# A change to a kernel

A Trainium2 kernel in raw Bass. Each change is traced through the code before it is run; then its result is given, and at the end why.

## The inputs

The reference program's inputs, by name, type and shape:

~~~text
x: float32 [8, 128, 256]
ctx_2048: float32 [8, 128, 256]
g_xattn: float32 [2]
g_ffn: float32 [2]
L0_xattn_ssm_kernel: float32 [16, 256]
L0_xattn_D: float32 [16]
L0_ffn_base_W: float32 [256, 256]
L0_ffn_router_W: float32 [32, 256]
L0_ffn_A: float32 [64, 256]
L0_ffn_B: float32 [256, 64]
L0_ffn_biases: float32 [64]
L1_xattn_wq: float32 [256, 256]
L1_xattn_bq: float32 [256]
L1_xattn_wkv: float32 [512, 256]
L1_xattn_bkv: float32 [512]
L1_xattn_wp: float32 [256, 256]
L1_xattn_bp: float32 [256]
L1_ffn_gate: float32 [8, 256]
L1_ffn_expert_bias: float32 [8]
L1_ffn_w1: float32 [8, 128, 256]
L1_ffn_w2: float32 [8, 256, 128]
L1_ffn_w3: float32 [8, 128, 256]
L1_ffn_shared_w1: float32 [128, 256]
L1_ffn_shared_w2: float32 [256, 128]
L1_ffn_shared_w3: float32 [128, 256]
~~~

## The kernel

This version passes the check below. Parts that the changes do not touch are left out, as marked.

~~~python
from contextlib import ExitStack
import concourse.bass as bass
from concourse import mybir
F32 = mybir.dt.float32
BF16 = mybir.dt.bfloat16
ALU = mybir.AluOpType
ACT = mybir.ActivationFunctionType
AX = mybir.AxisListType
P = 128
VW = 32
NB = 8
DM = 256
NH0, HD0 = 16, 8
NL = DM // P
NH1, HD1 = 16, 16
NR, RP, TOPK = 64, 2, 8
NE, HID = 8, 128
GT = 4
NG = NB // GT
# ... lines 20 to 24 left out
GONE = -3.0e38
FULL = 3.0e38
NS = 14
D_AT, BIAS_AT = 0, NH0
# ... lines 29 to 32 left out
ROWS = G_AT + 4
class Steps:
    def __init__(self, eng, sem):
        self.eng, self.sem, self.n = eng, sem, 0
    def mark(self, ins):
        ins.then_inc(self.sem, 1)
        self.n += 1
    def wait(self):
        self.eng.wait_ge(self.sem, self.n)
def build(nc, x, ctxr, kpad, consts, rows, cols, wff, bt, wkv, wqp, gate, w1, w3, w2, sw1, sw3, sw2, out):
    with ExitStack() as ctx:
        def sb(name, shape, dt=F32):
            return ctx.enter_context(nc.sbuf_tensor(name, shape, dt))
        def sem(name):
            return ctx.enter_context(nc.semaphore(name))
        PS = ctx.enter_context(nc.psum_tensor("PS", [P, 8, 512], F32))
        X = sb("X", [P, NB, DM])
        CT = sb("CT", [P, NL, NB, P])
# ... lines 51 to 54 left out
        CON = sb("CON", [P, 2 * P + 8])
        ROW = sb("ROW", [P, ROWS])
# ... lines 57 to 59 left out
        WKV = sb("WKV", [P, NL, 2 * DM])
        WQP = sb("WQP", [P, 4, DM])
        IDB = sb("IDB", [P, P], BF16)
        TG = sb("TG", [P, 4])
        MV = sb("MV", [P, NB, 2])
        ST6 = sb("ST6", [P, NB, 6])
# ... lines 66 to 71 left out
        SWPB = sb("SWPB", [P, DM])
        BPG = sb("BPG", [P, DM])
        ONES = sb("ONES", [P, P])
        SM = sb("SM", [P, 512])
        I = CON[:, 0:P]
# ... lines 77 to 92 left out
        FE = t(2 * 32).rearrange("p (a n) -> p a n", a=2)
        FE1 = t(2 * 32).rearrange("p (a n) -> p a n", a=2)
        FS = t(2 * 32).rearrange("p (a n) -> p a n", a=2)
        FL = t(2 * NR).rearrange("p (a n) -> p a n", a=2)
        FR = t(2 * NR).rearrange("p (a n) -> p a n", a=2)
        FSP = t(2 * NR).rearrange("p (a n) -> p a n", a=2)
        FM8 = t(2 * 8).rearrange("p (a n) -> p a n", a=2)
        FSUM = t(2)
        FRS = t(2)
        FMG = t(2 * NR).rearrange("p (a n) -> p a n", a=2)
# ... lines 103 to 106 left out
        W1 = t(NL * NE * HID, BF16).rearrange("p (k e n) -> p k e n", k=NL, e=NE)
        W3 = t(NL * NE * HID, BF16).rearrange("p (k e n) -> p k e n", k=NL, e=NE)
        W2 = t(NE * DM, BF16).rearrange("p (e n) -> p e n", e=NE)
        SW1 = t(NL * HID).rearrange("p (k n) -> p k n", k=NL)
        SW3 = t(NL * HID).rearrange("p (k n) -> p k n", k=NL)
        SW2 = t(DM)
        GW = t(NL * NE).rearrange("p (k n) -> p k n", k=NL)
        HST = t(512)
        XPB = t(NB * DM).rearrange("p (b d) -> p b d", b=NB)
        t = carve(R2)
        WQI = t(4 * DM, BF16).rearrange("p (w k n) -> p w k n", w=2, k=NL)
# ... lines 118 to 130 left out
        AQ = t(2 * DM, BF16).rearrange("p (a d) -> p a d", a=2)
        AQT = t(2 * DM, BF16).rearrange("p (a k n) -> p a k n", a=2, k=NL)
        AQH = t(2 * DM).rearrange("p (a c n) -> p a c n", a=2, c=2)
# ... lines 134 to 142 left out
        XBT = t(2 * NL * 512, BF16).rearrange("p (a k n) -> p a k n", a=2, k=NL)
        Q0 = t(2 * DM).rearrange("p (a d) -> p a d", a=2)
        Y = t(2 * DM).rearrange("p (a d) -> p a d", a=2)
# ... lines 146 to 149 left out
        MZT = t2(NG * NL * 512).rearrange("p (g k n) -> p g k n", g=NG, k=NL)
        HS = t(2 * 512).rearrange("p (a n) -> p a n", a=2)
        HT = t(2 * 512, BF16).rearrange("p (a n) -> p a n", a=2)
        AM, AS, AR = SM[:, 0:8], SM[:, 8:16], SM[:, 16:24]
# ... lines 154 to 178 left out
        wev = sem("wev")
        swp = sem("swp")
        ktr, kev = sem("ktr"), sem("kev")
        vtr, vev = sem("vtr"), sem("vev")
        isum = sem("isum")
        x1 = sem("x1")
        f_ln, f_rs, f_z = sem("f_ln"), sem("f_rs"), sem("f_z")
        f_tr, f_zt, f_mm = sem("f_tr"), sem("f_zt"), sem("f_mm")
        f_ex, f_rt, f_mt, f_me, f_lo, x2 = (sem("f_ex"), sem("f_rt"), sem("f_mt"), sem("f_me"), sem("f_lo"),
                                            sem("x2"))
        ones_s = sem("ones_s")
        v_ones = sem("v_ones")
        xpb = sem("xpb")
        a_ln, a_rs, a_z, a_zq = sem("a_ln"), sem("a_rs"), sem("a_z"), sem("a_zq")
        a_tr, a_zt, a_mm, a_q0, a_qt, a_q = (sem("a_tr"), sem("a_zt"), sem("a_mm"), sem("a_q0"), sem("a_qt"),
                                             sem("a_q"))
        a_s, a_mx, a_sub, a_et, a_ex, a_pv = (sem("a_s"), sem("a_mx"), sem("a_sub"), sem("a_et"), sem("a_ex"),
                                              sem("a_pv"))
        o_pe, o_nt = sem("o_pe"), sem("o_nt")
        o_n, o_q, o_tr, o_ev, o_mm, o_y, x3 = (sem("o_n"), sem("o_q"), sem("o_tr"), sem("o_ev"), sem("o_mm"),
                                               sem("o_y"), sem("x3"))
        m_ln, m_rs, m_z, m_tr, m_zt, m_gl, m_ge, m_gt = (sem("m_ln"), sem("m_rs"), sem("m_z"), sem("m_tr"),
                                                         sem("m_zt"), sem("m_gl"), sem("m_ge"), sem("m_gt"))
        e_xb, e_tr, e_td, e_h, e_si, e_ht, e_acc = (sem("e_xb"), sem("e_tr"), sem("e_td"), sem("e_h"),
# ... lines 203 to 208 stand in the diff
        MGT = 2 * GT + 4
        block = ctx.enter_context(nc.Block())
        def pool_has(h):
            return h % 2 == 1 and h < 13
        def dve_sums(n):
            return n % 4 == 3
        def products(eng, a, h):
            k = CT[:, a, :, HD0 * h:HD0 * h + HD0]
# ... lines 217 to 224 stand in the diff
            for n in range(len(TC) - 1):
                lo, hi = TC[n], TC[n + 1]
                src = bass.AP(kpad.tensor, lo * 384, [[1, P], [384, hi - lo], [1, 2 * P]])
                sp.dma_start(T[:, lo:hi, :], src).then_inc(L["k%d" % n], 16)
            sp.dma_start(WKV[:, :, :], wkv).then_inc(L["wkv"], 16)
# ... lines 230 to 232 left out
            for name, dst, src in (("gate", GW, gate), ("sw1", SW1, sw1), ("sw3", SW3, sw3)):
                sp.dma_start(dst, src).then_inc(L[name], 16)
            sp.dma_start(SW2, sw2).then_inc(L["sw2"], 16)
            for b in range(NB):
                sp.wait_ge(x4, b + 1)
                sp.dma_start(out[b], X[:, b, :]).then_inc(stored, 16)
            sp.wait_ge(stored, 16 * NB)
        @block.gpsimd
        def _(pool):
            nc.gpsimd.memset(ONES[:, :], 1.0).then_inc(ones_s, 1)
# ... lines 243 to 245 left out
            def sums(n):
# ... lines 247 to 253 left out
                nc.gpsimd.tensor_tensor(SUM[:, n % 2, :, n // 2, :], A2[:, m % 2, :, 0, :], A2[:, m % 2, :, 1, :],
                                        ALU.add).then_inc(sum_p, 1)
# ... lines 256 to 265 left out
            for name, dst, src in (("w1", W1, w1), ("w3", W3, w3), ("w2", W2, w2)):
                pool.dma_start(dst, src).then_inc(L[name], 16)
            pool.wait_ge(prep, PREP)
            def block_keys(b):
                if b == 0:
# ... lines 271 to 279 stand in the diff
            def bias_rows(b):
                pool.wait_ge(x2, b + 1)
                nc.gpsimd.tensor_tensor(XPB[:, b, :], X[:, b, :], BPG[:, :], ALU.add).then_inc(xpb, 1)
            def finish(b):
                pool.wait_ge(o_y, b + 1)
                nc.gpsimd.tensor_tensor(Y[:, b % 2, :], Y[:, b % 2, :], SWPB[:, :], ALU.mult).then_inc(o_sc, 1)
                pool.wait_ge(o_sc, b + 1)
                nc.gpsimd.tensor_tensor(X[:, b, :], Y[:, b % 2, :], XPB[:, b, :], ALU.add).then_inc(x3, 1)
            def expert_rows(u):
                g, e = divmod(u, NE)
                pool.wait_ge(m_gt, MGT * (g + 1))
                if u >= 2:
                    pool.wait_ge(e_tr, u - 1)
                for j in range(GT):
                    b = GT * g + j
# ... lines 295 to 312 stand in the diff
        def _(act):
            act.dma_start(X[:, :, :], x).then_inc(L["x"], 16)
            act.dma_start(CON[:, :], consts).then_inc(L["con"], 16)
            act.dma_start(ROW[:, :], rows.to_broadcast([P, ROWS])).then_inc(L["row"], 16)
# ... lines 317 to 319 left out
            nc.scalar.activation(TG[:, :], ROW[:, G_AT:G_AT + 4], ACT.Tanh).then_inc(gates, 1)
            nc.scalar.preload_act_table_set("natural_log_exp_and_others")
            act.wait_ge(ones_s, 2)
            def rstd(sem_in, count, lo, hi, done, base):
# ... lines 324 to 327 left out
                nc.scalar.activation(RS[:, lo:hi], LNV[:, lo:hi], ACT.Exp, scale=-0.5).then_inc(done, 1)
# ... lines 329 to 339 left out
            def keys_out(u):
                g, c = divmod(u, 2)
                act.wait_ge(ktr, u + 1)
                nc.scalar.activation(KT[:, c, GT * g:GT * g + GT, :],
                                     PS[:, 4, :].rearrange("p (b m) -> p b m", b=GT),
                                     ACT.Identity, bias=COL[:, 2 + c:3 + c]).then_inc(kev, 1)
# ... lines 346 to 352 left out
            def f_exp(b):
                act.wait_ge(f_mm, b + 1)
                nc.scalar.activation(FE[:, b % 2, :], PS[:, 6 + b % 2, 0:32], ACT.Exp, scale=-1.0
                                     ).then_inc(f_ex, 1)
            def f_mev(b):
                act.wait_ge(f_mt, b + 1)
                nc.scalar.activation(FMT[0:NR, b % 2, :], PS[0:NR, 2 + b % 2, 0:P], ACT.Copy, scale=LORA
                                     ).then_inc(f_me, 1)
            def a_rstd(b):
                rstd(a_ln, 2 * (b + 1), b, b + 1, a_rs, 2 * b)
            def a_zq_(b):
                act.wait_ge(a_z, 5 * (b + 1))
                nc.scalar.activation(AQ[:, b % 2, :], AT_[:, b % 2, :], ACT.Copy, bias=-ROUND).then_inc(a_zq, 1)
# ... lines 366 to 380 stand in the diff
                nc.scalar.activation(ET[:, b % 2, 4 * k:4 * k + 4, :],
                                     PS[:, 4 + k % 2, :].rearrange("p (h n) -> p h n", h=4), ACT.Exp
                                     ).then_inc(a_ex, 1)
# ... lines 384 to 386 left out
            def o_q_(b):
                act.wait_ge(o_n, 6 * (b + 1))
                nc.scalar.activation(OQ[:, b % 2, :], OT_[:, b % 2, :], ACT.Copy, bias=-ROUND).then_inc(o_q, 1)
            def o_y_(b):
                act.wait_ge(o_mm, b + 1)
                if b >= 2:
                    act.wait_ge(x3, b - 1)
                nc.scalar.activation(Y[:, b % 2, :], PS[:, 6, P:P + DM], ACT.Copy, scale=OS[:, b:b + 1]
                                     ).then_inc(o_y, 1)
# ... lines 396 to 400 left out
            def m_rstd(b):
                rstd(m_ln, 2 * (b + 1), b, b + 1, m_rs, 2 * b)
            def m_zt_(b):
                act.wait_ge(m_tr, b + 1)
                nc.scalar.copy(MZT[:, b // GT, :, P * (b % GT):P * (b % GT) + P],
                               PS[:, 6, 0:DM].rearrange("p (k n) -> p k n", k=NL)).then_inc(m_zt, 1)
            def m_ge_(g):
                act.wait_ge(m_gl, g + 1)
                if g >= 1:
# ... lines 410 to 439 stand in the diff
                if s >= 1:
                    a_exp(s - 1, 0)
                if s >= 5:
                    m_rstd(s - 5)
# ... lines 444 to 462 left out
                if s + 3 < NB:
                    a_zq_(s + 3)
                if s >= 5:
                    m_zt_(s - 5)
            m_ge_(0)
            for b in range(NB - 2, NB):
                m_rstd(b - 2)
                o_q_(b)
# ... lines 471 to 488 stand in the diff
            st = Steps(dve, ln0)
            st_z = Steps(dve, z0)
            def toeplitz(h):
                if h in TC:
                    dve.wait_ge(L["k%d" % TC.index(h)], 16)
                V_.scalar_tensor_tensor(T[:, h, 0:P], J, ROW[:, D_AT + h:D_AT + h + 1], T[:, h, 0:P],
                                        ALU.mult, ALU.add).then_inc(toep, 1)
# ... lines 496 to 575 left out
            def values_out(b):
                if b == 0:
                    dve.wait_ge(v_ones, 2)
                dve.wait_ge(vtr, b + 1)
                V_.tensor_tensor(V[:, b, :, 0:16], PS[:, 5, 0:DM].rearrange("p (h d) -> p h d", h=NH1),
                                 ROW[:, BV_AT:BV_AT + DM].rearrange("p (h d) -> p h d", h=NH1), ALU.add
                                 ).then_inc(vev, 1)
            def stats(b, s):
                s.mark(V_.bn_stats(ST6[:, b, :], X[:, b, :]))
                s.wait()
                s.mark(V_.bn_aggr(MV[:, b, :], ST6[:, b, :]))
            s_ln, s_rt, s_z = Steps(dve, f_ln), Steps(dve, f_rt), Steps(dve, f_z)
# ... lines 588 to 623 stand in the diff
                                        ALU.add).then_inc(x2, 1)
            s_al, s_az, s_on = Steps(dve, a_ln), Steps(dve, a_z), Steps(dve, o_n)
            def a_stats(b, k):
                if k == 0:
                    dve.wait_ge(x2, b + 1)
                    s_al.mark(V_.bn_stats(ST6[:, b, :], X[:, b, :]))
                else:
                    s_al.wait()
                    s_al.mark(V_.bn_aggr(MV[:, b, :], ST6[:, b, :]))
            def a_quant(b, k):
                a, s = b % 2, s_az
                s.wait()
# ... lines 636 to 661 left out
            def o_norm(b, k):
                a, s = b % 2, s_on
                o = PS[:, 7, :].rearrange("p (h d) -> p h d", h=NH1)
                s.wait()
# ... lines 666 to 675 left out
                elif k == 4:
                    s.mark(V_.reciprocal(OR[:, b:b + 1], OS[:, b:b + 1]))
                else:
                    if b >= 2:
                        dve.wait_ge(o_q, b - 1)
                    s.mark(V_.tensor_scalar(OT_[:, a, :], O[:, a, :], OR[:, b:b + 1], ROUND, ALU.mult, ALU.add))
# ... lines 682 to 688 stand in the diff
                    s_ml.mark(V_.bn_aggr(MV[:, b, :], ST6[:, b, :]))
            def m_rows(b):
                dve.wait_ge(m_rs, 2 * (b + 1))
                V_.tensor_scalar(MX[:, b, :], X[:, b, :], MV[:, b, 0:1], RS[:, b:b + 1], ALU.subtract, ALU.mult
                                 ).then_inc(m_z, 1)
            def m_gates(g):
# ... lines 695 to 697 left out
                s.wait()
                s.mark(V_.reciprocal(GS[:, :, :], GE1[:, :, :]))
                s.wait()
                s.mark(V_.tensor_tensor(GL[:, :, 0:NE], GS[:, :, :],
                                        ROW[:, EB_AT:EB_AT + NE].unsqueeze(1).to_broadcast([P, GT, NE]), ALU.add))
                s.wait()
                for j in range(GT):
                    s.mark(V_.max(GM[:, j, :], GL[:, j, :]))
                s.wait()
                for j in range(GT):
                    s.mark(V_.match_replace(GR[:, j, :], GM[:, j, :], GL[:, j, :], GONE))
# ... lines 709 to 749 stand in the diff
                if norm:
                    o_norm(s - 2, 1)
                if now:
                    a_max(s, 1)
                if norm:
# ... lines 755 to 769 left out
                if new:
                    a_quant(s + 3, 2)
                if moe:
                    m_stats(s - 4, 0)
                if new:
                    a_quant(s + 3, 3)
                if moe:
# ... lines 777 to 810 stand in the diff
                        b = GT * g + j
                        V_.scalar_tensor_tensor(X[:, b, :], PS[:, j // 2, DM * (j % 2):DM * (j % 2) + DM],
                                                TG[:, 3:4], X[:, b, :], ALU.mult, ALU.add).then_inc(x4, 1)
        @block.tensor
        def _(pe):
            M = nc.tensor.matmul
            TR = nc.tensor.transpose
# ... lines 818 to 825 left out
            def convolve(h):
# ... lines 827 to 832 left out
                M(PS[:, (2 * h) % 4, :], T[:, h, 0:P], KV[:, 0, h, :], start=True, stop=True).then_inc(conv, 1)
                M(PS[:, (2 * h + 1) % 4, :], T[:, h, P:2 * P], KV[:, 0, h, :], start=True, stop=False)
                M(PS[:, (2 * h + 1) % 4, :], T[:, h, 0:P], KV[:, 1, h, :], start=False, stop=True).then_inc(conv, 1)
            pe.wait_ge(L["con"], 16)
            convolve(0)
            convolve(1)
            q_transposes()
# ... lines 840 to 855 stand in the diff
                else:
                    pe.wait_ge(v_dg, 3)
                for k in range(NL):
                    ins = M(PS[:, 5, 0:DM], CT[:, k, b, :], WKV[:, k, DM:2 * DM],
                            start=(k == 0), stop=(k == NL - 1))
                ins.then_inc(vtr, 1)
# ... lines 862 to 869 left out
            pe.wait_ge(v_dg, 2)
            pe.wait_ge(ones_s, 1)
# ... lines 872 to 874 left out
            def turn_sums(b):
                if b == 0:
                    pe.wait_ge(sum_d, sum(dve_sums(n) for n in range(2 * NH0)))
                    pe.wait_ge(sum_p, sum(not dve_sums(n) for n in range(2 * NH0)))
                    pe.wait_ge(prod, 2 * NH0)
                if b >= 2:
                    pe.wait_ge(x1, b - 1)
                for a in range(NL):
                    ins = TR(PS[:, b % 2, P * a:P * a + P], SUM[:, a, b, :, :].rearrange("p h j -> p (h j)"), I)
                ins.then_inc(isum, 1)
            def f_transpose(b):
                pe.wait_ge(f_z, b + 1)
                if b >= 2:
                    pe.wait_ge(f_me, b - 1)
                for k in range(NL):
                    ins = TR(PS[:, 2 + b % 2, P * k:P * k + P], FZ[:, b % 2, P * k:P * k + P], I)
                ins.then_inc(f_tr, 1)
            def f_dense(b):
                pe.wait_ge(f_zt, b + 1)
                if b >= 2:
                    pe.wait_ge(x2, b - 1)
                for k in range(NL):
                    ins = M(PS[:, 6 + b % 2, 0:352], FZT[:, b % 2, k, :], WFF[:, k, :],
                            start=(k == 0), stop=(k == NL - 1))
                ins.then_inc(f_mm, 1)
            def f_mid_t(b):
                pe.wait_ge(f_rt, FRT * (b + 1))
                TR(PS[0:NR, 2 + b % 2, 0:P], FMG[:, b % 2, :], I).then_inc(f_mt, 1)
            def f_lora(b):
                pe.wait_ge(f_me, b + 1)
                M(PS[:, 6 + b % 2, 96:352], FMT[0:NR, b % 2, :], BT[:, :], start=False, stop=True,
# ... lines 906 to 925 stand in the diff
                elif s >= 6:
# ... lines 927 to 952 stand in the diff
                    pe.wait_ge(a_q, 2 * (b + 1))
                pe.wait_ge(kbd, 2 * b + c + 1)
                if b >= 1:
                    pe.wait_ge(a_sub, 2 * (b - 1) + c + 1)
                elif c == 0:
                    pe.wait_ge(x1, NB)
                else:
                    pe.wait_ge(f_me, NB)
                for n in range(2):
                    ins = M(PS[:, 2 * c + n, :], AQH[:, b % 2, c, :],
                            KBD[:, b % 2, 8 * c + 4 * n:8 * c + 4 * n + 4, :].rearrange("p k m -> p (k m)"),
                            start=True, stop=True)
                ins.then_inc(a_s, 1)
# ... lines 966 to 972 stand in the diff
                    ins = TR(PS[:, 4 + k % 2, P * h:P * h + P], SS[:, b % 2, 4 * k + h, :], I)
                ins.then_inc(a_et, 1)
            def a_values(b, k):
                if b >= 1 and k == 0:
                    pe.wait_ge(o_n, 6 * (b - 1) + 2)
                elif k == 0:
                    pe.wait_ge(x2, NB)
                pe.wait_ge(a_ex, 4 * b + k + 1)
# ... lines 981 to 985 left out
            def o_rows(b):
                pe.wait_ge(o_pe, b + 1)
                for k in range(4):
                    ins = TR(PS[:, 7, P * k:P * k + P], OTS[:, b % 2, P * k:P * k + P], I)
                ins.then_inc(o_nt, 1)
            def o_transpose(b):
                pe.wait_ge(o_q, b + 1)
                if b + 5 < NB:
                    pe.wait_ge(a_q, 2 * (b + 6))
                elif b < NB - 1:
                    chain_free(b + 3)
                else:
                    pe.wait_ge(m_zt, NB - 3)
                for k in range(NL):
                    at = 64 * k
                    ins = TR(PS[:, 6, at:at + 64].bitcast(BF16), OQ[:, b % 2, P * k:P * k + P], IDB[:, :])
                ins.then_inc(o_tr, 1)
            def o_project(b):
                pe.wait_ge(o_ev, b + 1)
                for k in range(NL):
# ... lines 1006 to 1019 stand in the diff
                    pe.wait_ge(o_y, b + 3)
                else:
                    pe.wait_ge(m_zt, b)
                for k in range(NL):
                    ins = TR(PS[:, 6, P * k:P * k + P], MX[:, b, P * k:P * k + P], I)
                ins.then_inc(m_tr, 1)
            def m_logits(g):
                if g == 0:
                    pe.wait_ge(L["gate"], 16)
                pe.wait_ge(m_zt, GT * (g + 1))
                for j in range(GT):
                    for k in range(NL):
                        ins = M(PS[:, 6, NE * j:NE * j + NE], MZT[:, g, k, P * j:P * j + P], GW[:, k, :],
                                start=(k == 0), stop=(k == NL - 1))
                ins.then_inc(m_gl, 1)
            for s in range(NB + 1):
# ... lines 1036 to 1057 left out
                if s + 1 < NB:
                    a_scores(s + 1, 1)
                if s >= 3:
                    o_project(s - 3)
                if s >= 1:
                    a_values(s - 1, 2)
# ... lines 1064 to 1073 stand in the diff
                    pe.wait_ge(e_td, u)
                else:
                    pe.wait_ge(o_n, 6 * (NB - 1) + 2)
                for k in range(NL):
                    for j in range(GT):
# ... lines 1079 to 1133 stand in the diff
    import concourse.bacc as bacc
    from concourse.bass_utils import run_bass_kernel_spmd
    def chunks(w):
# ... lines 1137 to 1172 left out
~~~

## The check

Each version is built for the chip and then run in the instruction-level simulator with its race detector on. The run must end, and the outputs must be finite and agree with the reference within bounds. A version can fail by a data race, a semaphore race, a deadlock, NaN or inf, wrong values, a read of memory that it has not written, or a refusal by the build. The simulator fills memory that was never written with NaN and refuses most reads of bytes that still belong to an earlier tile.

## Change 1, to the kernel above

~~~diff
--- before.py
+++ after.py
@@ -203,6 +203,7 @@
                                                     sem("e_si"), sem("e_ht"), sem("e_acc"))
         o_sc = sem("o_sc")
         v_dg = sem("v_dg")
+        y_d, x3_d = sem("y_d"), sem("x3_d")
         x4, stored = sem("x4"), sem("stored")
         PREP = 15
         FRT = 8
@@ -217,8 +218,12 @@
             return eng.tensor_tensor(KV[:, a, h, :].rearrange("p (b i j) -> p b i j", b=NB, i=8),
                                      k.unsqueeze(3).to_broadcast([P, NB, 8, 8]),
                                      k.unsqueeze(2).to_broadcast([P, NB, 8, 8]), ALU.mult)
+        def a_bank(b):
+            return 4 if b < 2 else 6
         TC = [0, 2, 6, 10, NH0]
         UNITS = NG * (NE + 1)
+        def expert(v):
+            return v - v // (NE + 1) - 1
         @block.sync
         def _(sp):
             sp.dma_start(CT[:, :, :, :], ctxr).then_inc(L["ctx"], 16)
@@ -271,9 +276,9 @@
                     pool.wait_ge(kev, 2)
                 if b == GT:
                     pool.wait_ge(kev, 2 * NG)
-                if b >= 2:
-                    pool.wait_ge(a_s, 2 * (b - 1))
                 for c in range(2):
+                    if b >= 2:
+                        pool.wait_ge(a_s, 2 * (b - 2) + c + 1)
                     nc.gpsimd.tensor_tensor(KBD[:, b % 2, 8 * c:8 * c + 8, :],
                                             KT[:, c, b, :].unsqueeze(1).to_broadcast([P, 8, P]),
                                             MASK.unsqueeze(2).to_broadcast([P, 8, P]), ALU.mult).then_inc(kbd, 1)
@@ -295,18 +300,19 @@
                     nc.gpsimd.tensor_scalar(XB[:, u % 2, j, :], MX[:, b, :], GG[:, b, e:e + 1], 1.0,
                                             ALU.mult, ALU.mult).then_inc(e_xb, 1)
             pool.wait_ge(isum, NB)
+            block_keys(0)
+            block_keys(1)
             for b in range(NB):
+                bias_rows(b)
+            pool.wait_ge(v_dg, 3)
+            for b in range(2, NB):
                 block_keys(b)
-                bias_rows(b)
-                if b == 0:
-                    pool.wait_ge(v_dg, 3)
                 if b >= 5:
                     finish(b - 5)
-            for b in range(NB - 5, NB - 1):
+            for b in range(NB - 5, NB - 2):
                 finish(b)
             expert_rows(0)
             expert_rows(1)
-            finish(NB - 1)
             for u in range(2, NG * NE):
                 expert_rows(u)
         @block.scalar
@@ -366,15 +372,15 @@
             def a_zt_(b):
                 act.wait_ge(a_tr, b + 1)
                 nc.scalar.copy(AQT[:, b % 2, :, :],
-                               PS[:, 6, 0:P].bitcast(BF16).rearrange("p (k n) -> p k n", k=NL)).then_inc(a_zt, 1)
+                               PS[:, a_bank(b), 0:P].bitcast(BF16).rearrange("p (k n) -> p k n", k=NL)).then_inc(a_zt, 1)
             def a_q0_(b):
                 act.wait_ge(a_mm, b + 1)
-                nc.scalar.activation(Q0[:, b % 2, :], PS[:, 6, P:P + DM], ACT.Copy, scale=AS[:, b:b + 1]
+                nc.scalar.activation(Q0[:, b % 2, :], PS[:, a_bank(b), P:P + DM], ACT.Copy, scale=AS[:, b:b + 1]
                                      ).then_inc(a_q0, 1)
             def a_q_(b):
                 act.wait_ge(a_qt, b + 1)
                 for c in range(2):
-                    nc.scalar.activation(AQH[:, b % 2, c, :], PS[:, 6, P * c:P * c + P], ACT.Identity,
+                    nc.scalar.activation(AQH[:, b % 2, c, :], PS[:, a_bank(b), P * c:P * c + P], ACT.Identity,
                                          bias=COL[:, c:c + 1], scale=WS[:, c:c + 1]).then_inc(a_q, 1)
             def a_exp(b, k):
                 act.wait_ge(a_et, 4 * b + k + 1)
@@ -410,30 +416,27 @@
                     act.wait_ge(m_gt, MGT * g)
                 nc.scalar.activation(GE[:, :, :], PS[:, 6, 0:GT * NE].rearrange("p (b n) -> p b n", b=GT), ACT.Exp,
                                      scale=-1.0).then_inc(m_ge, 1)
-            for s in range(NB + 2):
+            keys_out(0)
+            keys_out(1)
+            for s in range(NB + 3):
                 if 1 <= s <= NB:
                     f_evac(s - 1)
-                if s >= 2:
-                    f_mev(s - 2)
                 if s < NB:
                     f_rstd(s)
                 if 1 <= s <= NB:
                     f_exp(s - 1)
-                if s < 2 * NG:
-                    keys_out(s)
-                if s == NB:
-                    a_rstd(0)
-                    a_zq_(0)
-            a_rstd(1)
-            a_zt_(0)
-            a_zq_(1)
-            a_q0_(0)
-            a_rstd(2)
-            a_q_(0)
-            a_zt_(1)
-            a_q0_(1)
-            a_q_(1)
-            a_zq_(2)
+                if s in (5, 7):
+                    keys_out((s - 1) // 2)
+                if s >= NB:
+                    a_rstd(s - NB)
+                if 2 <= s <= NB + 1:
+                    f_mev(s - 2)
+                if s > NB:
+                    a_zt_(s - NB - 1)
+                    a_q0_(s - NB - 1)
+                    a_q_(s - NB - 1)
+                if s >= NB:
+                    a_zq_(s - NB)
             for s in range(NB + 1):
                 if s + 2 < NB:
                     a_zt_(s + 2)
@@ -471,18 +474,15 @@
                 o_ev_(b)
                 o_y_(b)
                 m_zt_(b - 2)
+            for b in range(NB - 2, NB):
+                m_rstd(b)
+                m_zt_(b)
+            m_ge_(1)
             for v in range(UNITS):
                 act.wait_ge(e_h, 2 * v + 1)
                 if v >= 2:
                     act.wait_ge(e_ht, v - 1)
-                nc.scalar.activation(HS[:, v % 2, :], PS[:, 2 + v % 2, :], ACT.Silu).then_inc(e_si, 1)
-                if v == 2:
-                    m_rstd(NB - 2)
-                    m_rstd(NB - 1)
-                    m_zt_(NB - 2)
-                    m_zt_(NB - 1)
-                if v == 4:
-                    m_ge_(1)
+                nc.scalar.activation(HS[:, v % 2, :], PS[:, 2 + 2 * (v % 2), :], ACT.Silu).then_inc(e_si, 1)
         @block.vector
         def _(dve):
             V_ = nc.vector
@@ -588,36 +588,43 @@
             def f_x1(b):
                 dve.wait_ge(isum, b + 1)
                 V_.tensor_tensor(X[:, b, :], X[:, b, :], PS[:, b % 2, 0:DM], ALU.add).then_inc(x1, 1)
-                dve.wait_ge(x1, b + 1)
-                stats(b, s_ln)
+            def f_stats(b, k):
+                if k == 0:
+                    dve.wait_ge(x1, b + 1)
+                    s_ln.mark(V_.bn_stats(ST6[:, b, :], X[:, b, :]))
+                else:
+                    s_ln.wait()
+                    s_ln.mark(V_.bn_aggr(MV[:, b, :], ST6[:, b, :]))
             def f_z_(b):
                 dve.wait_ge(f_rs, 2 * (b + 1))
                 if b >= 2:
                     dve.wait_ge(f_tr, b - 1)
                 s_z.mark(V_.tensor_scalar(FZ[:, b % 2, :], X[:, b, :], MV[:, b, 0:1], RS[:, b:b + 1],
                                           ALU.subtract, ALU.mult))
-            def f_route(b):
+            def f_route(b, k):
                 a, s = b % 2, s_rt
-                dve.wait_ge(f_ex, b + 1)
-                s.mark(V_.tensor_scalar(FE1[:, a, :], FE[:, a, :], 1.0, None, ALU.add))
                 s.wait()
-                s.mark(V_.reciprocal(FS[:, a, :], FE1[:, a, :]))
-                s.wait()
-                s.mark(V_.tensor_tensor(FL[:, a, :].rearrange("p (r c) -> p r c", c=RP),
-                                        FS[:, a, :].unsqueeze(2).to_broadcast([P, NR // RP, RP]),
-                                        ROW[:, BIAS_AT:BIAS_AT + NR].rearrange("p (r c) -> p r c", c=RP), ALU.add))
-                s.wait()
-                s.mark(V_.max(FM8[:, a, :], FL[:, a, :]))
-                s.wait()
-                s.mark(V_.match_replace(FR[:, a, :], FM8[:, a, :], FL[:, a, :], GONE))
-                s.wait()
-                s.mark(V_.scalar_tensor_tensor(FSP[:, a, :], FR[:, a, :], GONE, FL[:, a, :], ALU.is_equal, ALU.mult,
-                                               accum_out=FSUM[:, a:a + 1]))
-                s.wait()
-                s.mark(V_.reciprocal(FRS[:, a:a + 1], FSUM[:, a:a + 1]))
-                s.wait()
-                s.mark(V_.scalar_tensor_tensor(FMG[:, a, :], PS[:, 6 + a, 32:96], FRS[:, a:a + 1],
-                                               FSP[:, a, :], ALU.mult, ALU.mult))
+                if k == 0:
+                    dve.wait_ge(f_ex, b + 1)
+                    s.mark(V_.tensor_scalar(FE1[:, a, :], FE[:, a, :], 1.0, None, ALU.add))
+                elif k == 1:
+                    s.mark(V_.reciprocal(FS[:, a, :], FE1[:, a, :]))
+                elif k == 2:
+                    s.mark(V_.tensor_tensor(FL[:, a, :].rearrange("p (r c) -> p r c", c=RP),
+                                            FS[:, a, :].unsqueeze(2).to_broadcast([P, NR // RP, RP]),
+                                            ROW[:, BIAS_AT:BIAS_AT + NR].rearrange("p (r c) -> p r c", c=RP), ALU.add))
+                elif k == 3:
+                    s.mark(V_.max(FM8[:, a, :], FL[:, a, :]))
+                elif k == 4:
+                    s.mark(V_.match_replace(FR[:, a, :], FM8[:, a, :], FL[:, a, :], GONE))
+                elif k == 5:
+                    s.mark(V_.scalar_tensor_tensor(FSP[:, a, :], FR[:, a, :], GONE, FL[:, a, :], ALU.is_equal,
+                                                   ALU.mult, accum_out=FSUM[:, a:a + 1]))
+                elif k == 6:
+                    s.mark(V_.reciprocal(FRS[:, a:a + 1], FSUM[:, a:a + 1]))
+                else:
+                    s.mark(V_.scalar_tensor_tensor(FMG[:, a, :], PS[:, 6 + a, 32:96], FRS[:, a:a + 1],
+                                                   FSP[:, a, :], ALU.mult, ALU.mult))
             def f_out(b):
                 dve.wait_ge(f_lo, b + 1)
                 V_.scalar_tensor_tensor(X[:, b, :], PS[:, 6 + b % 2, 96:352], TG[:, 2:3], X[:, b, :], ALU.mult,
@@ -682,7 +689,10 @@
             s_ml, s_mg = Steps(dve, m_ln), Steps(dve, m_gt)
             def m_stats(b, k):
                 if k == 0:
-                    dve.wait_ge(x3, b + 1)
+                    if b < NB - 2:
+                        dve.wait_ge(x3, b + 1)
+                    else:
+                        dve.wait_ge(x3_d, b - NB + 3)
                     s_ml.mark(V_.bn_stats(ST6[:, b, :], X[:, b, :]))
                 else:
                     s_ml.wait()
@@ -709,41 +719,57 @@
                 s.wait()
                 s.mark(V_.scalar_tensor_tensor(GG[:, GT * g:GT * g + GT, :], GR[:, :, 0:NE], GONE, GS[:, :, :],
                                                ALU.is_equal, ALU.mult))
-            for s in range(NB + 2):
-                if s < NB:
+            for s in range(NB + 3):
+                new, route, end = s < NB, 2 <= s <= NB + 1, s >= 3
+                if route:
+                    f_route(s - 2, 0)
+                if new:
                     f_x1(s)
-                if s >= 2:
-                    f_out(s - 2)
-                if s < NB:
+                if route:
+                    f_route(s - 2, 1)
+                if new:
+                    f_stats(s, 0)
+                if route:
+                    f_route(s - 2, 2)
+                if new:
+                    f_stats(s, 1)
+                if route:
+                    f_route(s - 2, 3)
+                if end:
+                    f_out(s - 3)
+                if route:
+                    f_route(s - 2, 4)
+                if new:
+                    values_out(s)
+                if route:
+                    f_route(s - 2, 5)
+                if new:
                     f_z_(s)
-                if s < NB:
-                    values_out(s)
-                if 1 <= s <= NB:
-                    f_route(s - 1)
+                if route:
+                    f_route(s - 2, 6)
                 if s == NB - 1:
                     a_stats(0, 0)
                     a_stats(0, 1)
-                    a_stats(1, 0)
-                    a_stats(1, 1)
-                if s == NB:
-                    for k in range(5):
-                        a_quant(0, k)
-            a_stats(2, 0)
-            a_quant(1, 0)
-            a_stats(2, 1)
-            for k in range(1, 5):
-                a_quant(1, k)
-            for k in range(5):
-                a_quant(2, k)
+                if s >= NB:
+                    a_quant(s - NB, 0)
+                    a_quant(s - NB, 1)
+                if route:
+                    f_route(s - 2, 7)
+                if s >= NB:
+                    a_quant(s - NB, 2)
+                    a_stats(s - NB + 1, 0)
+                    a_quant(s - NB, 3)
+                    a_stats(s - NB + 1, 1)
+                    a_quant(s - NB, 4)
             for s in range(NB + 2):
-                now, norm, new, moe = s < NB, s >= 2, s + 3 < NB, 4 <= s
+                now, norm, new, moe = s < NB, s >= 2, s + 3 < NB, s >= 4
                 if now:
                     a_max(s, 0)
-                if new:
+                if new and s >= 1:
                     a_stats(s + 3, 0)
                 if now:
                     a_subtract(s, 0)
-                if new:
+                if new and s >= 1:
                     a_stats(s + 3, 1)
                 if norm:
                     o_norm(s - 2, 0)
@@ -777,34 +803,39 @@
                     m_stats(s - 4, 1)
                 if new:
                     a_quant(s + 3, 4)
-            dve.wait_ge(ones_s, 3)
-            m_gates(0)
+            def finish(b):
+                dve.wait_ge(o_y, b + 1)
+                V_.tensor_tensor(Y[:, b % 2, :], Y[:, b % 2, :], SWPB[:, :], ALU.mult).then_inc(y_d, 1)
+                dve.wait_ge(xpb, b + 1)
+                dve.wait_ge(y_d, b - NB + 3)
+                V_.tensor_tensor(X[:, b, :], Y[:, b % 2, :], XPB[:, b, :], ALU.add).then_inc(x3_d, 1)
             def turned(u):
                 dve.wait_ge(e_tr, u + 1)
                 V_.tensor_copy(XBT[:, u % 2, :, :], PS[:, 7, :].bitcast(BF16).rearrange("p (k n) -> p k n", k=NL)
                                ).then_inc(e_td, 1)
+            dve.wait_ge(ones_s, 3)
+            m_gates(0)
+            finish(NB - 2)
+            m_stats(NB - 2, 0)
+            m_rows(NB - 3)
+            m_stats(NB - 2, 1)
             turned(0)
-            m_rows(NB - 3)
+            finish(NB - 1)
+            m_stats(NB - 1, 0)
+            m_stats(NB - 1, 1)
+            m_rows(NB - 2)
+            m_rows(NB - 1)
+            m_gates(1)
             for v in range(UNITS):
                 g, e = divmod(v, NE + 1)
-                u = NE * g + e
-                if e < NE and u + 1 < NG * NE:
-                    turned(u + 1)
+                if v >= 1 and (v + 1) % (NE + 1) and v + 1 < UNITS:
+                    turned(expert(v + 1))
                 dve.wait_ge(e_h, 2 * v + 2)
                 dve.wait_ge(e_si, v + 1)
                 if v >= 2:
                     dve.wait_ge(e_acc, v - 1)
-                dst = HT[:, v % 2, :] if e < NE else HST
-                V_.tensor_tensor(dst, HS[:, v % 2, :], PS[:, 4 + v % 2, :], ALU.mult).then_inc(e_ht, 1)
-                if v == 1:
-                    for b in range(NB - 2, NB):
-                        m_stats(b, 0)
-                        m_stats(b, 1)
-                if v == 2:
-                    m_rows(NB - 2)
-                    m_rows(NB - 1)
-                if v == 4:
-                    m_gates(1)
+                dst = HT[:, v % 2, :] if e >= 1 else HST
+                V_.tensor_tensor(dst, HS[:, v % 2, :], PS[:, 3 + 2 * (v % 2), :], ALU.mult).then_inc(e_ht, 1)
                 if e == NE:
                     dve.wait_ge(e_acc, v + 1)
                     for j in range(GT):
@@ -840,16 +871,17 @@
             for h in range(2, NH0):
                 convolve(h)
             pe.wait_ge(L["wkv"], 16)
-            def keys(u):
+            def keys(u, k):
                 g, c = divmod(u, 2)
-                if u >= 1:
-                    pe.wait_ge(kev, u)
-                else:
-                    pe.wait_ge(wev, 1)
-                for k in range(NL):
-                    ins = M(PS[:, 4, :], WKV[:, k, P * c:P * c + P],
-                            CT[:, k, GT * g:GT * g + GT, :], start=(k == 0), stop=(k == NL - 1))
-                ins.then_inc(ktr, 1)
+                if k == 0:
+                    if u >= 1:
+                        pe.wait_ge(kev, u)
+                    else:
+                        pe.wait_ge(wev, 1)
+                ins = M(PS[:, 4, :], WKV[:, k, P * c:P * c + P],
+                        CT[:, k, GT * g:GT * g + GT, :], start=(k == 0), stop=(k == NL - 1))
+                if k == NL - 1:
+                    ins.then_inc(ktr, 1)
             def values(b):
                 if b >= 1:
                     pe.wait_ge(vev, b)
@@ -906,20 +938,6 @@
                   skip_group_check=True).then_inc(f_lo, 1)
             pe.wait_ge(L["wff"], 16)
             pe.wait_ge(L["bt"], 16)
-            for s in range(NB + 2):
-                if s < NB:
-                    turn_sums(s)
-                    values(s)
-                if 1 <= s <= NB:
-                    f_transpose(s - 1)
-                if s >= 2:
-                    f_mid_t(s - 2)
-                if s < 2 * NG:
-                    keys(s)
-                if 1 <= s <= NB:
-                    f_dense(s - 1)
-                if s >= 2:
-                    f_lora(s - 2)
             def chain_free(s):
                 if s == NB + 1:
                     pe.wait_ge(m_ge, 1)
@@ -927,26 +945,30 @@
                     pe.wait_ge(m_zt, s - 5)
                 elif s >= 4:
                     pe.wait_ge(o_y, s - 3)
-                elif s >= -1:
+                elif s >= 1:
                     pe.wait_ge(a_q, 2 * (s + 2))
+                elif s == 0:
+                    pe.wait_ge(x2, NB - 1)
+                elif s == -1:
+                    pe.wait_ge(a_q, 2)
                 else:
-                    pe.wait_ge(x2, NB - 1)
+                    pe.wait_ge(kev, 2 * NG)
             def a_transpose(b):
                 pe.wait_ge(a_zq, b + 1)
                 chain_free(b - 2)
                 for k in range(NL):
-                    ins = TR(PS[:, 6, 64 * k:64 * k + 64].bitcast(BF16), AQ[:, b % 2, P * k:P * k + P], IDB[:, :])
+                    ins = TR(PS[:, a_bank(b), 64 * k:64 * k + 64].bitcast(BF16), AQ[:, b % 2, P * k:P * k + P], IDB[:, :])
                 ins.then_inc(a_tr, 1)
             def a_project(b):
                 pe.wait_ge(a_zt, b + 1)
                 for k in range(NL):
-                    ins = M(PS[:, 6, P:P + DM], AQT[:, b % 2, k, :], WQI[:, 0, k, :], start=(k == 0),
+                    ins = M(PS[:, a_bank(b), P:P + DM], AQT[:, b % 2, k, :], WQI[:, 0, k, :], start=(k == 0),
                             stop=(k == NL - 1))
                 ins.then_inc(a_mm, 1)
             def a_q_transpose(b):
                 pe.wait_ge(a_q0, b + 1)
                 for c in range(2):
-                    ins = TR(PS[:, 6, P * c:P * c + P], Q0[:, b % 2, P * c:P * c + P], I)
+                    ins = TR(PS[:, a_bank(b), P * c:P * c + P], Q0[:, b % 2, P * c:P * c + P], I)
                 ins.then_inc(a_qt, 1)
             def a_scores(b, c):
                 if c == 0:
@@ -966,7 +988,7 @@
             def a_turn(b, k):
                 pe.wait_ge(a_sub, 2 * b + k // 2 + 1)
                 if b == 0:
-                    pe.wait_ge((kev, vev)[k % 2], (2 * NG, NB)[k % 2])
+                    pe.wait_ge((a_q, vev)[k % 2], (4, NB)[k % 2])
                 if 4 * b + k >= 2:
                     pe.wait_ge(a_ex, 4 * b + k - 1)
                 for h in range(4):
@@ -1006,14 +1028,38 @@
                     ins = M(PS[:, 6, P:P + DM], OQT[:, b % 2, k, :], WQI[:, 1, k, :], start=(k == 0),
                             stop=(k == NL - 1))
                 ins.then_inc(o_mm, 1)
-            a_transpose(0)
-            a_project(0)
-            a_q_transpose(0)
-            a_scores(0, 0)
-            a_transpose(1)
-            a_project(1)
+            keys(0, 0)
+            keys(0, 1)
+            keys(1, 0)
+            keys(1, 1)
+            turn_sums(0)
+            turn_sums(1)
+            for s in range(NB + 3):
+                if 1 <= s <= NB:
+                    f_transpose(s - 1)
+                if s < NB:
+                    values(s)
+                if s >= 3:
+                    f_lora(s - 3)
+                if 4 <= s < NB:
+                    keys(s // 2, s % 2)
+                if 1 <= s <= NB:
+                    f_dense(s - 1)
+                if 2 <= s + 1 < NB:
+                    turn_sums(s + 1)
+                if 2 <= s <= NB + 1:
+                    f_mid_t(s - 2)
+                if s > NB:
+                    a_project(s - NB - 1)
+                if s == NB + 2:
+                    a_scores(0, 0)
+                if s == NB:
+                    a_transpose(0)
+                if s > NB:
+                    a_q_transpose(s - NB - 1)
+                if s == NB + 1:
+                    a_transpose(1)
             a_scores(0, 1)
-            a_q_transpose(1)
             def m_transpose(b):
                 pe.wait_ge(m_z, b + 1)
                 if b < NB - 2:
@@ -1064,10 +1110,6 @@
                     a_values(s - 1, 3)
                 if s >= 5:
                     m_transpose(s - 5)
-            m_logits(0)
-            o_rows(NB - 1)
-            o_transpose(NB - 2)
-            o_project(NB - 2)
             def e_turn(u):
                 pe.wait_ge(e_xb, GT * (u + 1))
                 if u >= 1:
@@ -1079,55 +1121,59 @@
                         at = 256 * k + 64 * j
                         ins = TR(PS[:, 7, at:at + 64].bitcast(BF16), XB[:, u % 2, j, P * k:P * k + P], IDB[:, :])
                 ins.then_inc(e_tr, 1)
-            def e_hidden(v):
+            def e_hidden(v, n):
                 g, e = divmod(v, NE + 1)
-                u = NE * g + e
-                if e < NE:
-                    pe.wait_ge(e_td, u + 1)
-                for n, (w, s) in enumerate(((W1, SW1), (W3, SW3))):
-                    if v >= 2:
-                        pe.wait_ge((e_si, e_ht)[n], v - 1)
-                    for k in range(NL):
-                        lhs = w[:, k, e, :] if e < NE else s[:, k, :]
-                        rhs = XBT[:, u % 2, k, :] if e < NE else MZT[:, g, k, :]
-                        ins = M(PS[:, 2 + 2 * n + v % 2, :], lhs, rhs, start=(k == 0), stop=(k == NL - 1))
-                    ins.then_inc(e_h, 1)
+                if e >= 1 and n == 0:
+                    pe.wait_ge(e_td, expert(v) + 1)
+                if v >= 2:
+                    pe.wait_ge((e_si, e_ht)[n], v - 1)
+                elif n == 0 and v == 0:
+                    pe.wait_ge(a_sub, 2 * NB)
+                elif n == 0:
+                    pe.wait_ge(a_ex, 4 * NB)
+                w, sw = ((W1, SW1), (W3, SW3))[n]
+                for k in range(NL):
+                    lhs = w[:, k, e - 1, :] if e >= 1 else sw[:, k, :]
+                    rhs = XBT[:, expert(v) % 2, k, :] if e >= 1 else MZT[:, g, k, :]
+                    ins = M(PS[:, 2 + 2 * (v % 2) + n, :], lhs, rhs, start=(k == 0), stop=(k == NL - 1))
+                ins.then_inc(e_h, 1)
             def e_out(v):
                 g, e = divmod(v, NE + 1)
                 pe.wait_ge(e_ht, v + 1)
                 if e == 0 and g >= 1:
                     pe.wait_ge(x4, GT * g)
                 for j in range(GT):
-                    src = HT[:, v % 2, :] if e < NE else HST
+                    src = HT[:, v % 2, :] if e >= 1 else HST
                     ins = M(PS[:, j // 2, DM * (j % 2):DM * (j % 2) + DM], src[:, P * j:P * j + P],
-                            W2[:, e, :] if e < NE else SW2, start=(e == 0 and j % 2 == 0),
+                            W2[:, e - 1, :] if e >= 1 else SW2, start=(e == 0 and j % 2 == 0),
                             stop=(e == NE), skip_group_check=True)
                 ins.then_inc(e_acc, 1)
             for name in ("w1", "w3", "w2", "sw1", "sw3", "sw2"):
                 pe.wait_ge(L[name], 16)
-            pe.wait_ge(a_sub, 2 * NB)
-            pe.wait_ge(a_ex, 4 * NB)
+            o_rows(NB - 1)
+            m_logits(0)
+            o_transpose(NB - 2)
+            e_hidden(0, 0)
+            o_project(NB - 2)
             m_transpose(NB - 4)
+            e_hidden(0, 1)
+            o_transpose(NB - 1)
             e_turn(0)
-            o_transpose(NB - 1)
-            for v in range(UNITS + 1):
-                g, e = divmod(v, NE + 1)
-                u = NE * g + e
+            o_project(NB - 1)
+            m_transpose(NB - 3)
+            e_hidden(1, 0)
+            e_hidden(1, 1)
+            m_transpose(NB - 2)
+            m_transpose(NB - 1)
+            m_logits(1)
+            for v in range(1, UNITS + 1):
                 if v < UNITS:
-                    if v >= 1 and e < NE and u + 1 < NG * NE:
-                        e_turn(u + 1)
-                    e_hidden(v)
-                if v >= 1:
-                    e_out(v - 1)
-                if v == 0:
-                    o_project(NB - 1)
-                    m_transpose(NB - 3)
-                    e_turn(1)
-                if v == 2:
-                    m_transpose(NB - 2)
-                    m_transpose(NB - 1)
-                if v == 3:
-                    m_logits(1)
+                    if (v + 1) % (NE + 1) and v + 1 < UNITS:
+                        e_turn(expert(v + 1))
+                    if v >= 2:
+                        e_hidden(v, 0)
+                        e_hidden(v, 1)
+                e_out(v - 1)
 _OUT = ((8, 128, 256), "float32")
 def kernel(**inputs):
     import numpy as np
~~~

### Trace

1. Hunks in order.
 - New semaphores y_d and x3_d. `a_bank(b)` gives bank 4 for b<2, else 6. `expert(v)` is added.
 - Pool: block_keys waits per half c. Key blocks 0 and 1 come first, then all bias_rows, then v_dg 3. finish covers blocks 0..5 only.
 - ACT: a_zt_, a_q0_ and a_q_ use a_bank. keys_out(0) and (1) precede an 11-trip loop. Expert units start after all m_zt_ and m_ge_(1), and Silu reads bank 2+2*(v%2).
 - DVE: f_stats and f_route are split into steps. finish(6) and (7) move here. The product reads bank 3+2*(v%2). The shared expert becomes e==0.
 - PE: keys split by k, new F loop, chain_free changed, a_turn waits a_q 4, new expert order.

2. Key blocks. Can KBD be overwritten early? Slot b%2, half c was read by a_scores(b-2,c). PE issues scores in order (0,0), (0,1), (1,0), so a_s reaches 2(b-2)+c+1 with that read. For b=2, c=0 this is 1; for b=7, c=1 it is 12. Both halves are covered.

3. v_dg 3 now follows block_keys(1) and bias_rows. PE waits v_dg 3 in values(0) at s=0, and turn_sums(7) issues at s=6. `pool.wait_ge(isum, NB)` therefore already carries v_dg 3.

4. Early keys. PE keys(0) waits wev 1 and keys(1) waits kev 1; ACT drains both before its loop. keys(2) runs at s=4,5 and keys(3) at s=6,7, and ACT drains at s=5 and s=7. Between its two k halves bank 4 sees no other writer, because values uses bank 5. The kev total is 4 = 2*NG. KT's placement and COL's load are in left-out lines. KT is now written before the sum_d/sum_p wait of turn_sums(0), so an alias cannot be excluded from what is printed, nor is one shown.

5. F loop, first trips. DVE s=0: x1(0), stats, values_out(0), f_z(0) needing f_rs 2 from ACT s=0. PE s=1: f_transpose(0), values(1), f_dense(0), turn_sums(2) with x1 1. DVE s=2: f_route(0,0) needs f_ex 1, set at ACT s=1; f_x1(2) needs isum 3, set at PE s=1. PE s=2 ends with f_mid_t(0) on f_rt 8; eight marks equal FRT.

6. Middle trip, s=3. PE: f_transpose(2) needs f_z 3 and f_me 1 (ACT s=2), then values(3), f_lora(0), and f_dense(2) needing x2 1. DVE f_out(0) at s=3 needs f_lo 1, issued before f_dense(2), and the DVE steps before it need only f_ex 2 and isum 4. No cycle.
 Does anything clear bank 6 between f_dense(0) and f_lora(0)? f_dense(1) uses bank 7 and f_dense(2) comes after. FE[0] is rewritten by f_exp(2) after f_mm 3, which follows x2 1, hence route(0). FMG[0] is rewritten at DVE s=4, after f_out(0) saw f_lo 1, later than f_mid_t(0).

7. Tail trips.
 - s=8: ACT a_rstd(0) uses a_ln 2 from DVE s=7, then f_mev(6). DVE a_quant(0,0..1) sits before f_route(6,7), and ACT issues a_rstd(0) before f_mev(6), so f_rt 56 arrives. f_dense(7) needs x2 6, which is f_out(5) at DVE s=8 ahead of a_quant.
 - PE a_transpose(0) waits a_zq 1 and kev 4: bank 4 is drained.
 - s=9: a_project(0) needs a_zt 1, then q_transpose(0). ACT a_q_(0) precedes a_zq_(1). PE a_transpose(1) waits a_q 2.
 - s=10: f_lora(7) has f_me 8 from ACT s=9; then a_project(1), a_scores(0,0) with kbd 1 and x1 8, q_transpose(1). ACT a_zq_(2) gets a_z 15 from DVE.
 a_stats covers 0 at s=7, then 1, 2, 3, and s+3 for s>=1 starts at 4: none missed or doubled.

8. Banks 4 and 6 after the prologue. Block 2 goes to bank 6 on x2 7, meaning f_out(6), the last even block. Block 3 waits a_q 6. a_turn(0, even) enters bank 4 on a_q 4, both chains read out. Odd k enters bank 5 on vev 8. a_scores(0,1) takes banks 2,3 on f_me 8.

9. finish on DVE. Pool x3 ends at 6. ACT o_y_(7) waits x3 6, which is finish(5), the same Y slot; o_y_(6) waits 5. m_stats(5) waits x3 6. DVE finish(6) waits o_y 7, xpb 7, y_d 1; m_stats(6) waits x3_d 1. finish(7) uses y_d 2 and x3_d 2. Same-engine reads of fresh results are thus held by semaphores, as the Trainium skill's VectorE page demands. SWPB was read by pool before x3 6, so its producer is ordered for DVE too.

10. Transition. PE: o_rows(7), m_logits(0) on m_zt 4, o_transpose(6) on m_ge 1, e_hidden(0,0) on a_sub 16 into bank 2, o_project(6), m_transpose(4) on o_y 7, o_transpose(7) on m_zt 5, e_turn(0) on o_n 44 and e_xb 4. Pool reaches expert_rows(0) after o_y 6 and m_gt 12, which DVE gives right after m_ge 1. m_transpose(5) needs m_z 6: DVE does m_rows(5) after finish(6), with m_rs 12 following m_zt 5. DVE turned(0) then gives e_td 1 for e_hidden(1,0), which enters banks 4,5 on a_ex 32.
 Can ACT m_zt_(6), which precedes m_rstd(7), lock? DVE m_rows(6) needs only m_rs 14, issued before it; m_transpose(6) follows; then m_rstd(7), m_rows(7), m_logits(1), m_ge_(1), m_gates(1). It closes. o_pe 8 comes from left-out lines, but its input a_values(7,3) is issued earlier.

11. Expert loop. v=0: bank 2 by ACT, bank 3 by DVE; v=1: 4 and 5; PE writes 2+2*(v%2)+n. Reuse waits on e_si/e_ht v-1. v=1: e_turn(1), e_out(0) on e_ht 1. v=2: e_turn(2) on e_td 2, from DVE's turned(1) at v=1. turned(2) overwrites XBT[0] at v=2, after e_h 4, so unit 1 has read it. v=8: no turn; v=9: expert(10)=8, e_td 8 already present. e_hidden(9) precedes e_out(8), which lets DVE pass e_acc 9 and raise x4 to 4 for e_out(9). v=17 ends, and e_out(17) issues at v=18.

12. Accumulation. e_out(0) sets start for j=0 and j=2, clearing banks 0 and 1. j=1 and j=3 find clear bits and overwrite, as the Trainium skill's PSUM page describes. The weight index e-1 runs 0..7. HST is rewritten at v=9 on e_acc 8, long after e_out(0). Banks 0,1 were released by a_sub 16.

13. No printed line shows a fault. The riskiest new accesses are the bank 4 chains, closed by kev 4, a_q 2 and a_q 4, and the XBT and bank rotation, closed by e_h and e_si/e_ht. What remains open is the early KT write and the COL read, whose lines are left out. The forecast is a pass.

Verdict before the run: it passes the check (chance of passing: 80 in 100).

### Result

The version passed the check.

## Why change 1 passed

A near version deadlocked:

~~~text
DeadlockException: Deadlock detected!
simulate(): machine quiescent with 29 timeline(s) still parked — deadlock:
  core 0 I-1380: parked on SemWait { wait: SyncWait { sync_type: semaphore, id: 156, ant_name: Some("f_lo"), wait_mode: sem_ge_imm, wait_value: Some(8), wait_reg: None }, receive_overhead_ns: 7 }
  core 0 I-2170: parked on SemWait { wait: SyncWait { sync_type: semaphore, id: 166, ant_name: Some("a_zt"), wait_mode: sem_ge_imm, wait_value: Some(1), wait_reg: None }, receive_overhead_ns: 29 }
  core 0 I-266: parked on SemWait { wait: SyncWait { sync_type: semaphore, id: 157, ant_name: Some("x2"), wait_mode: sem_ge_imm, wait_value: Some(8), wait_reg: None }, receive_overhead_ns: 35 }
[cut]
~~~

From that version to this one:

~~~diff
--- before.py
+++ after.py
@@ -1048,10 +1048,10 @@
                 if 2 <= s + 1 < NB:
                     turn_sums(s + 1)
+                if 2 <= s <= NB + 1:
+                    f_mid_t(s - 2)
                 if s > NB:
                     a_project(s - NB - 1)
                 if s == NB + 2:
                     a_scores(0, 0)
-                if 2 <= s <= NB + 1:
-                    f_mid_t(s - 2)
                 if s == NB:
                     a_transpose(0)
~~~

The tightest place is trip s=9 of the new prologue, where block 7's F tail meets block 0's attention chain. On ACT, `f_mev(s - 2)` is queued ahead of `a_zt_(s - NB - 1)`. So `a_zt` cannot reach 1 until `f_mev(7)` has seen `f_mt` 8, which only `f_mid_t(7)` on PE raises. In this version PE issues `f_mid_t(s - 2)` before `a_project(s - NB - 1)`. `f_mid_t(7)` needs `f_rt` 64, and DVE supplies it in the same trip without needing `a_zt`.

The near version had those two PE calls the other way round. PE stopped in `a_project(0)` on `a_zt` 1, with `f_mid_t(7)` behind it, while ACT stood at `f_mev(7)`. Its message shows I-2170 parked on `a_zt` 1, I-1380 on `f_lo` 8 (likely DVE's `f_out(7)`) and I-266 on `x2` 8 (likely Pool's `bias_rows(7)`). The last two are downstream: `f_lora(7)` was never issued. The ACT wait on `f_mt` 8 is not in the printed part of the message and follows from the code.

The rule comes from the code: each engine passes its `wait_ge` calls in program order, so a wait must not stand ahead of the instruction that its producer needs.

On a chip. No chip run of this version is shown, and a pass in the simulator leaves that open.

The trace in hindsight. The forecast was right. Step 7 covers the deciding trip but does not close it. It says "a_project(0) needs a_zt 1, then q_transpose(0)" and later "f_lora(7) has f_me 8 from ACT s=9". Both are true, but it never notes that `a_zt_(0)` queues behind `f_mev(7)`, nor that `f_mid_t(7)` must precede `a_project(0)`. Step 13 ranked the bank 4 chains and the expert rotation as riskiest, not this order. Steps 4 and 13 left the early KT write and the COL read open because their lines are not printed; the pass settles both for the simulator only. Step 10 rests on left-out lines for `o_pe` 8.

To carry over. When two stages are merged into one loop over several in-order engines, take each trip where they overlap and check that no engine waits for a result whose producer is queued behind something that engine issues later. Here that means `f_mid_t(7)` before `a_project(0)`, because ACT runs `f_mev(7)` before `a_zt_(0)`.
